# A change to a kernel

A Trainium2 kernel in raw Bass. Each change is traced through the code before it is run; then its result is given, and at the end why.

## The inputs

From the reference program:

~~~python
kernel_name = 'mk_audio_tower_d1_tok_audfeat256_r4_84e5c6'
~~~

The reference program's inputs, by name, type and shape:

~~~text
x: float32 [32, 256, 64]
L0_tok_w: float32 [64]
L0_tok_b: float32 [1]
L0_attn_Wq: float32 [64, 64]
L0_attn_bq: float32 [64]
L0_attn_Wk: float32 [64, 64]
L0_attn_bk: float32 [64]
L0_attn_Wv: float32 [64, 64]
L0_attn_bv: float32 [64]
L0_attn_Wo: float32 [64, 64]
L0_attn_bo: float32 [64]
L0_ffn_gamma: float32 [64]
L0_ffn_beta: float32 [64]
L0_ffn_Wr: float32 [64, 8]
L0_ffn_br: float32 [8]
L0_ffn_W1: float32 [8, 64, 128]
L0_ffn_b1: float32 [8, 128]
L0_ffn_W2: float32 [8, 128, 64]
L0_ffn_b2: float32 [8, 64]
~~~

## The kernel

This version passes the check below. Parts that the changes do not touch are left out, as marked.

~~~python
import concourse.bass as bass
from concourse import mybir
from concourse.alu_op_type import AluOpType as ALU
from contextlib import ExitStack
def audio_tower_kernel(
    nc: bass.Bass,
    x: bass.AP,
    tok_w: bass.AP,
    tok_b: bass.AP,
    Wq: bass.AP,
    bq: bass.AP,
    Wk: bass.AP,
# ... lines 13 to 26 left out
):
# ... lines 28 to 32 left out
    AX = mybir.AxisListType
    B, N, D = x.shape
    S = out.shape[1]
    P = 128
    T = N // P
    R = 2
    Q = S // R
    NE, HID = W1.shape[0], W1.shape[2]
    PAIRS = B // 2
    UNITS = PAIRS // 2
    TT = 2 * T
    G = 2 * R
    C = 2 * S
# ... lines 46 to 53 left out
    with ctx:
        def sb(name, shape, dt=fp32):
            return ctx.enter_context(nc.sbuf_tensor(name, shape, dt))
        def sem(name):
            return ctx.enter_context(nc.semaphore(name))
        ident = sb("ident", [P, P])
# ... lines 60 to 65 left out
        falling = sb("falling", [Q, NE])
# ... lines 67 to 72 left out
        woT = sb("woT", [D, D])
        bqk_col = sb("bqk_col", [P, 1])
        bv_col = sb("bv_col", [D, 1])
        wqk_hi = sb("wqk_hi", [P, 2 * D], fp32r)
        wqk_lo = sb("wqk_lo", [P, 2 * D], fp32r)
        wvx_hi = sb("wvx_hi", [P, VX], fp32r)
        wvx_lo = sb("wvx_lo", [P, VX], fp32r)
# ... lines 80 to 91 stand in the diff
        w1_lo = sb("w1_lo", [P, NE, HID], fp32r)
        b1_nat = sb("b1_nat", [NE, HID])
        b1_T = sb("b1_T", [HID, NE])
        b1_eff = sb("b1_eff", [HID, NE])
        w2_sb = sb("w2_sb", [HID, NE, D])
        b2_nat = sb("b2_nat", [NE, 2 * D])
        b2_col = sb("b2_col", [P, NE])
        pick = sb("pick", [P, NE, 2, D])
        spread = sb("spread", [P, NE, P], fp32r)
        X = sb("X", [P, B * T, D])
        H1 = sb("H1", [Q, PAIRS, G * D])
# ... lines 103 to 135 left out
        rden = sb("rden", [Q, G])
        rden_q = sb("rden_q", [Q, G])
        rden_qk = sb("rden_qk", [Q, G])
        attn = sb("attn", [Q, 2, R, D])
        TU = 2 * G
        usum = sb("usum", [Q, TU])
        umean = sb("umean", [Q, TU])
        uc = sb("uc", [Q, TU, D])
        usq = sb("usq", [Q, TU, D])
        usqsum = sb("usqsum", [Q, TU])
        uvar = sb("uvar", [Q, TU])
        urstd = sb("urstd", [Q, TU])
# ... lines 148 to 154 stand in the diff
        pr1 = sb("pr1", [Q, TU, NE])
        pm1 = sb("pm1", [Q, TU])
        sel1 = sb("sel1", [Q, TU, NE])
        lg2 = sb("lg2", [Q, TU, NE])
        top2 = sb("top2", [Q, TU])
        is2 = sb("is2", [Q, TU, NE])
        pr2 = sb("pr2", [Q, TU, NE])
        pm2 = sb("pm2", [Q, TU])
        sel2 = sb("sel2", [Q, TU, NE])
        gap = sb("gap", [Q, TU])
        tanh = sb("tanh", [Q, TU])
        wt1 = sb("wt1", [Q, TU])
        wt2 = sb("wt2", [Q, TU])
        mix1 = sb("mix1", [Q, TU, NE])
        mix2 = sb("mix2", [Q, TU, NE])
        mix = sb("mix", [Q, TU, NE])
        msplit = sb("msplit", [Q, G, 2, 2, NE], fp32r)
        mT = [sb(f"mT{i}", [P, C], fp32r) for i in range(2)]
        hid = [[sb(f"hid{i}_{c}", [HID, C]) for c in range(2)] for i in range(2)]
        mb = [sb(f"mb{i}", [P, C]) for i in range(2)]
        ye = [sb(f"ye{i}", [P, C]) for i in range(2)]
        acc = [sb(f"acc{i}", [P, C]) for i in range(2)]
        y = sb("y", [Q, PAIRS, G, D])
        PS = [ctx.enter_context(nc.psum_tensor(f"PS{i}", [P, 512], fp32)) for i in range(8)]
        srow = PS[0]
        zT_ps, csum_ps = PS[1][:, 0:C], PS[1][:, C:C + TT]
        qk_ps = PS[2][:, 0:C]
        v_ps = PS[3][0:Q, 0:G * VX]
        S_ps = [PS[4], PS[5]]
        ET_ps = [PS[6], PS[7]]
        OT_ps = PS[6][:, 0:S]
        back_ps = PS[7][0:Q, 0:R * P]
        hid_ps = [[PS[0], PS[1]], [PS[2], PS[3]]]
        y_ps = [PS[4], PS[5]]
        mb_ps = PS[6]
# ... lines 190 to 196 stand in the diff
        pre = sem("pre")
        expneg_ok, sq_ok, rstd_ok, zhi_ok = sem("expneg_ok"), sem("sq_ok"), sem("rstd_ok"), sem("zhi_ok")
        srow_ok = sem("srow_ok")
        CMP = TT
        cmp_ok = sem("cmp_ok")
        csum_ok = sem("csum_ok")
        RANK = 3 + TT
        ranked = sem("ranked")
        scattered = [sem(f"scattered{i}") for i in range(2)]
        h0_in = [sem(f"h0_in{i}") for i in range(2)]
        hb_ok = sem("hb_ok")
        gathered, zT_ok = sem("gathered"), sem("zT_ok")
        qkv_ok, qk_ok, k0_ok, v_ok = sem("qkv_ok"), sem("qk_ok"), sem("k0_ok"), sem("v_ok")
        S_ok, max_ok, exp_ok = sem("S_ok"), sem("max_ok"), sem("exp_ok")
        MAX = 3
        ETp_ok, ET_ok, OTp_ok, OT_ok, back_ok = (
            sem("ETp_ok"), sem("ET_ok"), sem("OTp_ok"), sem("OT_ok"), sem("back_ok"))
        FIN = 5
        h1_ok = sem("h1_ok")
# ... lines 216 to 223 stand in the diff
        hidp_ok, hid_ok, yp_ok, ye_ok, acc_ok = (
            sem("hidp_ok"), sem("hid_ok"), sem("yp_ok"), sem("ye_ok"), sem("acc_ok"))
        backB_ok, y_ok = sem("backB_ok"), sem("y_ok")
        stored = sem("stored")
        block = ctx.enter_context(nc.Block())
        def item(half, j, lag, count):
            m = half + (j - lag) // 2
            n = 2 * half + (j - lag)
            if isinstance(half, int) and not 0 <= n < count:
                return None
            return n, m, (j - lag) % 2
# ... lines 235 to 251 left out
        def first(n, k=1):
            return isinstance(n, int) and n < k
        @block.sync
        def _(sp):
            cuts = [0, 1, 2, 4, PAIRS]
            sp.dma_start(X[:, 0:TT, :], x_tiles[:, 0:TT, :]).then_inc(x_in[0], 16)
            sp.dma_start(w_bc[:, :], tok_w.partition_broadcast(P)).then_inc(cst_in, 16)
            sp.dma_start(b_col[:, :], tok_b.partition_broadcast(P)).then_inc(cst_in, 16)
            sp.dma_start(bo_bc[:, :], bo.partition_broadcast(P)).then_inc(cst_in, 16)
            for i in (1, 2):
                a, b = TT * cuts[i], TT * cuts[i + 1]
                sp.dma_start(X[:, a:b, :], x_tiles[:, a:b, :]).then_inc(x_in[i], 16)
            for i in range(2):
                sp.dma_start(wqk_nat[:, i, :], Wq).then_inc(attn_in, 16)
                sp.dma_start(wqk_nat[:, 2 + i, :], Wk).then_inc(attn_in, 16)
                sp.dma_start(wv_nat[:, i, :], Wv).then_inc(attn_in, 16)
            sp.dma_start(wo_nat[:, :], Wo).then_inc(attn_in, 16)
            sp.dma_start(bqk_col[0:D, :], bq.unsqueeze(1)).then_inc(attn_in, 16)
            sp.dma_start(bqk_col[D:P, :], bk.unsqueeze(1)).then_inc(attn_in, 16)
            sp.dma_start(bv_col[:, :], bv.unsqueeze(1)).then_inc(attn_in, 16)
            sp.dma_start(vbias[:, D:D + 1], bq[0:1].partition_broadcast(Q)).then_inc(attn_in, 16)
            sp.dma_start(vbias[:, D + 1:VX], bk[0:1].partition_broadcast(Q)).then_inc(attn_in, 16)
            a, b = TT * cuts[3], TT * cuts[4]
            sp.dma_start(X[:, a:b, :], x_tiles[:, a:b, :]).then_inc(x_in[3], 16)
# ... lines 276 to 286 stand in the diff
            def step_a(half, j):
                it = item(half, j, 2, PAIRS)
                if it:
                    n, m, i = it
                    sp.wait_ge(scattered[i], 16 * TT * (m + 1))
                    sp.dma_start(H1[:, bass.ds(n, 1), :].rearrange("p a (b f) -> p (a b) f", b=2),
                                 h_rows[:, bass.ds(2 * n, 2), :]).then_inc(h0_in[i], 16)
            run_a(sp, step_a)
            def step_b(half, j):
                it = item(half, j, 3, UNITS)
                if it:
                    n, m, i = it
                    sp.wait_ge(y_ok, n + 1)
# ... lines 300 to 303 left out
            sp.wait_ge(stored, 16 * UNITS)
        @block.gpsimd
        def _(pool):
            pool.memset(ident[:, :], 0.0).then_inc(pool_prep, 1)
            pool.memset(later[:, :], 1.0).then_inc(pool_prep, 1)
            pool.memset(ones_bf[:, :], 1.0).then_inc(pool_prep, 1)
            pool.memset(neg_half[:, :], -0.5).then_inc(pool_prep, 1)
            pool.wait_ge(pool_prep, 4)
            pool.affine_select(out=ident[:, :], in_=ident[:, :], compare_op=ALU.not_equal, fill=1.0,
                               base=0, pattern=[[-1, P]], channel_multiplier=1).then_inc(pool_prep, 1)
            pool.affine_select(out=later[:, :], in_=later[:, :], compare_op=ALU.is_gt, fill=0.0,
                               base=0, pattern=[[1, T * P]], channel_multiplier=-1).then_inc(pool_prep, 1)
            pool.iota(position[:, :], pattern=[[1, R], [R, Q]], base=0, channel_multiplier=0,
                      allow_small_or_imprecise_dtypes=True).then_inc(pool_prep, 1)
            pool.iota(index[:, :], pattern=[[0, 2], [P, T]], base=0, channel_multiplier=1,
                      allow_small_or_imprecise_dtypes=True).then_inc(pool_prep, 1)
            pool.iota(row_index[:, :], pattern=[[N, B], [P, T]], base=0, channel_multiplier=1,
                      allow_small_or_imprecise_dtypes=True).then_inc(pool_prep, 1)
            pool.iota(falling[:, :], pattern=[[-1, NE]], base=NE, channel_multiplier=0,
                      allow_small_or_imprecise_dtypes=True).then_inc(pool_prep, 1)
# ... lines 324 to 331 stand in the diff
                pool.affine_select(out=pick[:, :, :, :], in_=pick[:, :, :, :], compare_op=ALU.not_equal,
                                   fill=1.0, base=-2 * NE * part, pattern=[[-1, NE], [-NE, 2], [0, D]],
                                   channel_multiplier=1).then_inc(pool_prep, 1)
                pool.wait_ge(pool_prep, POOL_PREP - 1 + part)
            pool.wait_ge(cst_in, 16 * N_CST)
            def step_a(half, j):
                send = item(half, j, 1, PAIRS)
                if send:
                    pool.wait_ge(ranked, RANK * send[0] + 3)
                    pool.wait_ge(hb_ok, send[0] + 1)
                    if not first(send[0], 2):
                        pool.wait_ge(h0_in[send[2]], 16 * send[1])
                it = item(half, j, 0, PAIRS)
                if it:
# ... lines 346 to 349 left out
                    pool.tensor_tensor(hb[i][:, :, :], h[i][:, :, :], bo_bc[:, None, :].to_broadcast([P, TT, D]),
                                       ALU.add).then_inc(hb_ok, 1)
# ... lines 352 to 361 left out
            def step_b(half, j):
                norm_, main = item(half, j, 0, UNITS), item(half, j, 2, UNITS)
                for e in range(1, NE):
                    if main:
                        n, m, i = main
                        pool.wait_ge(ye_ok, NE * n + e + 1)
                        if e > 1:
# ... lines 369 to 375 stand in the diff
            run_b(pool, step_b)
        @block.scalar
        def _(act):
            act.wait_ge(pe_prep, 1)
            act.activation(wqk_hi[:, :], PS[0][:, 0:2 * D], ACT.Copy).then_inc(act_prep, 1)
            act.activation(woT[:, :], PS[1][0:D, 0:D], ACT.Copy).then_inc(act_prep, 1)
            act.wait_ge(pe_prep, 2)
            act.activation(wvx_hi[:, 0:D], PS[2][:, 0:D], ACT.Copy).then_inc(act_prep, 1)
            act.activation(wvx_hi[:, D:VX], PS[0][:, 0:D + 1:D], ACT.Copy).then_inc(act_prep, 1)
            act.activation(vbias[:, 0:D], PS[2][0:Q, D:2 * D], ACT.Copy).then_inc(act_prep, 1)
# ... lines 386 to 393 stand in the diff
                it = item(half, j, 4, PAIRS)
                if it:
                    n, m, i = it
                    for b in range(2):
                        act.wait_ge(ETp_ok, 2 * n + b + 1)
                        if not first(n):
                            act.wait_ge(OTp_ok, n)
                        act.activation(ET[b][:, :], ET_ps[b][0:Q, 0:R * S], ACT.Copy).then_inc(ET_ok, 1)
                it = item(half, j, 0, PAIRS)
# ... lines 403 to 407 left out
                if it:
# ... lines 409 to 412 left out
                    act.activation(zT[i][:, :], zT_ps, ACT.Copy).then_inc(zT_ok, 1)
# ... lines 414 to 426 left out
                if it:
                    n, m, i = it
                    act.wait_ge(pre, PRE * n + 9)
                    act.activation(sq[:, :, :], hc[:, :, :], ACT.Square).then_inc(sq_ok, 1)
                it = item(half, j, 2, PAIRS)
                if it:
# ... lines 433 to 437 left out
                    act.activation(qk[i][:, :], qk_ps, ACT.Identity, bias=bqk_col[:, 0:1]).then_inc(qk_ok, 1)
                it = item(half, j, 4, PAIRS)
                if it:
                    n, m, i = it
                    act.wait_ge(OTp_ok, n + 1)
                    if not first(n):
                        act.wait_ge(back_ok, n)
                    act.activation(OT[:, :], OT_ps, ACT.Copy).then_inc(OT_ok, 1)
                it = item(half, j, 0, PAIRS)
                if it:
                    n, m, i = it
                    act.wait_ge(pre, PRE * n + 12)
                    if not first(n, 2):
# ... lines 451 to 474 stand in the diff
                                act.wait_ge(yp_ok, k - 1)
                            act.activation(hid[e % 2][c][:, :], hid_ps[e % 2][c][:, 0:C], ACT.Gelu,
                                           bias=b1_eff[:, e:e + 1]).then_inc(hid_ok, 1)
                    if prep and e < 2:
# ... lines 479 to 499 stand in the diff
            pe.wait_ge(pool_prep, 5)
            pe.wait_ge(attn_in, 16 * N_ATTN)
            pe.transpose(PS[0][:, 0:D], wqk_nat[:, 0:2, :].rearrange("o c d -> o (c d)"), ident[0:D, 0:D])
            pe.transpose(PS[0][:, D:2 * D], wqk_nat[:, 2:4, :].rearrange("o c d -> o (c d)"), ident[0:D, 0:D])
            pe.transpose(PS[1][0:D, 0:D], wo_nat[:, :], ident[0:D, 0:D]).then_inc(pe_prep, 1)
            pe.wait_ge(act_prep, 2)
            pe.matmul(PS[2][:, 0:D], wv_nat[:, :, :].rearrange("o c d -> o (c d)"), woT[:, :], start=True, stop=True)
            pe.matmul(PS[2][0:Q, D:2 * D], bv_col[:, 0:1].to_broadcast([D, Q]), woT[:, :],
                      start=True, stop=True).then_inc(pe_prep, 1)
            pe.wait_ge(ffn_in, 16 * N_FFN)
# ... lines 510 to 516 stand in the diff
            pe.wait_ge(act_prep, 5)
            pe.wait_ge(dve_prep, DVE_PREP_PSUM)
            def step_a(half, j):
                it = item(half, j, 1, PAIRS)
                if it:
                    n, m, i = it
                    pe.wait_ge(pre, PRE * n + 3)
                    if not first(n):
                        pe.wait_ge(cmp_ok, CMP * n)
                    for t in range(TT):
                        last = pe.transpose(srow[:, t * P:(t + 1) * P],
                                            score[i][:, t:t + 1].to_broadcast([P, P]), ident[:, :])
# ... lines 529 to 595 left out
                if it:
# ... lines 597 to 603 left out
                    for g in range(G):
                        for w in (wvx_hi, wvx_lo):
                            last = pe.matmul(v_ps[:, g * VX:(g + 1) * VX], zT[i][:, g * Q:(g + 1) * Q], w[:, :],
                                             start=(w is wvx_hi), stop=(w is wvx_lo))
                    last.then_inc(qkv_ok, 1)
                it = item(half, j, 4, PAIRS)
                if it:
                    n, m, i = it
                    pe.wait_ge(OT_ok, n + 1)
                    pe.wait_ge(ET_ok, 2 * (n + 1))
                    for r in range(R):
                        last = pe.transpose(back_ps[:, r * P:(r + 1) * P], OT[:, r * Q:(r + 1) * Q], ident[:, :])
                    last.then_inc(back_ok, 1)
            run_a(pe, step_a)
            pe.wait_ge(h1_ok, FIN * PAIRS)
# ... lines 619 to 635 stand in the diff
                            for c in range(2):
                                last = pe.matmul(hid_ps[e % 2][c][:, 0:C], w[:, e, :], uT[i][c][:, :],
# ... lines 638 to 649 stand in the diff
                                             hid[f % 2][c][:, :], start=True, stop=True)
                        last.then_inc(yp_ok, 1)
                    if prep and e < 2:
                        n, m, i = prep
                        if e == 0:
                            pe.wait_ge(ln, LN * (n + 1))
                            if not first(n):
                                pe.wait_ge(mT_ok, n)
                        else:
                            pe.wait_ge(uT_ok, 2 * n + 1)
                        for g in range(G):
                            last = pe.transpose(aux_ps[:, g * Q:(g + 1) * Q],
# ... lines 662 to 669 stand in the diff
                        for g in range(G):
# ... lines 671 to 703 stand in the diff
            dve.wait_ge(act_prep, 5)
            dve.tensor_tensor(wqk_lo[:, :], PS[0][:, 0:2 * D], wqk_hi[:, :], ALU.subtract).then_inc(dve_prep, 1)
            dve.tensor_tensor(wvx_lo[:, 0:D], PS[2][:, 0:D], wvx_hi[:, 0:D], ALU.subtract).then_inc(dve_prep, 1)
            dve.tensor_tensor(wvx_lo[:, D:VX], PS[0][:, 0:D + 1:D], wvx_hi[:, D:VX], ALU.subtract)\
                .then_inc(dve_prep, 1)
            dve.wait_ge(ffn_in, 16 * N_FFN)
# ... lines 710 to 728 stand in the diff
                if isinstance(n, int) and n < 3:
                    dve.wait_ge(x_in[n], 16)
                Xn = X[:, bass.ds(TT * n, TT), :]
                dve.tensor_tensor(xw[:, :].rearrange("p (t d) -> p t d", d=D), Xn,
                                  w_bc[:, None, :].to_broadcast([P, TT, D]), ALU.mult).then_inc(pre, 1)
                dve.wait_ge(pre, PRE * n + 1)
                dve.tensor_reduce(ssum[:, :], xw[:, :].rearrange("p (t d) -> p t d", d=D), AX.X, ALU.add)\
                    .then_inc(pre, 1)
                dve.wait_ge(pre, PRE * n + 2)
                dve.tensor_scalar(score[i][:, :], ssum[:, :], b_col[:, 0:1], None, ALU.add).then_inc(pre, 1)
            def pre_gate(it):
                n, m, i = it
                Xn = X[:, bass.ds(TT * n, TT), :]
                dve.wait_ge(expneg_ok, n + 1)
                dve.tensor_scalar(gate1[:, :], expneg[:, :], 1.0, None, ALU.add).then_inc(pre, 1)
# ... lines 744 to 751 left out
                dve.tensor_reduce(hsum[:, :], h[i][:, :, :], AX.X, ALU.add).then_inc(pre, 1)
                dve.wait_ge(pre, PRE * n + 7)
                dve.tensor_scalar(hmean[:, :], hsum[:, :], 1.0 / D, None, ALU.mult).then_inc(pre, 1)
                dve.wait_ge(pre, PRE * n + 8)
                dve.tensor_tensor(hc[:, :, :], h[i][:, :, :], hmean[:, :, None].to_broadcast([P, TT, D]),
                                  ALU.subtract).then_inc(pre, 1)
            def pre_var(it):
                n, m, i = it
                dve.wait_ge(sq_ok, n + 1)
                dve.tensor_reduce(sqsum[:, :], sq[:, :, :], AX.X, ALU.add).then_inc(pre, 1)
                dve.wait_ge(pre, PRE * n + 10)
                dve.tensor_scalar(hvar[:, :], sqsum[:, :], 1.0 / D, EPS, ALU.mult, ALU.add).then_inc(pre, 1)
# ... lines 764 to 785 left out
            def make_onehot(it):
# ... lines 787 to 789 left out
                dve.tensor_tensor(ahead[:, :], rowsum[:, :], csum_ps, ALU.subtract).then_inc(ranked, 1)
# ... lines 791 to 796 left out
                dve.tensor_tensor(rank[:, :], ahead[:, :], index[:, :], ALU.add).then_inc(ranked, 1)
# ... lines 798 to 801 left out
            def row_max(it):
# ... lines 803 to 811 left out
                dve.tensor_scalar(nmax[i][:, :], smax[:, :], -SCALE, None, ALU.mult).then_inc(max_ok, 1)
            def kv_out(it):
# ... lines 814 to 817 left out
                dve.tensor_tensor(v[i][:, :, :], v_ps.rearrange("p (g c) -> p g c", g=G),
                                  vbias[:, None, :].to_broadcast([Q, G, VX]), ALU.add).then_inc(v_ok, 1)
# ... lines 820 to 823 left out
            def residual(it):
# ... lines 825 to 829 left out
                dve.scalar_tensor_tensor(out=rden_q[:, :], in0=v[i][:, :, D], scalar=0.0, in1=rden[:, :],
                                         op0=ALU.not_equal, op1=ALU.mult).then_inc(h1_ok, 1)
                dve.wait_ge(h1_ok, FIN * n + 2)
                dve.scalar_tensor_tensor(out=rden_qk[:, :], in0=v[i][:, :, D + 1], scalar=0.0, in1=rden_q[:, :],
                                         op0=ALU.not_equal, op1=ALU.mult).then_inc(h1_ok, 1)
# ... lines 835 to 855 left out
            dve.wait_ge(pool_prep, POOL_PREP)
            run_a(dve, step_a)
            def norm(it, part):
                n, m, i = it
                rows = H1[:, bass.ds(2 * n, 2), :].rearrange("p c (g d) -> p (c g) d", d=D)
                if part == 0:
                    dve.tensor_reduce(usum[:, :], rows, AX.X, ALU.add).then_inc(ln, 1)
                    dve.wait_ge(ln, LN * n + 1)
                    dve.tensor_scalar(umean[:, :], usum[:, :], 1.0 / D, None, ALU.mult).then_inc(ln, 1)
                    dve.wait_ge(ln, LN * n + 2)
                    dve.tensor_tensor(uc[:, :, :], rows, umean[:, :, None].to_broadcast([Q, TU, D]), ALU.subtract)\
                        .then_inc(ln, 1)
                if part == 1:
                    dve.wait_ge(usq_ok, n + 1)
                    dve.tensor_reduce(usqsum[:, :], usq[:, :, :], AX.X, ALU.add).then_inc(ln, 1)
                    dve.wait_ge(ln, LN * n + 4)
                    dve.tensor_scalar(uvar[:, :], usqsum[:, :], (1.0 + EPS) / D, EPS * EPS, ALU.mult, ALU.add)\
                        .then_inc(ln, 1)
                if part == 2:
# ... lines 875 to 942 stand in the diff
                    last.then_inc(top, 1)
            def step_b(half, j):
                nxt, prep, main, fin = (item(half, j, lag, UNITS) for lag in range(4))
                for e in range(NE):
                    if main:
                        n, m, i = main
                        k = NE * n + e
                        dve.wait_ge(yp_ok, k + 1)
                        dve.wait_ge(mb_ok, k + 1)
                        if e == 0:
                            if not first(n, 2):
                                dve.wait_ge(backB_ok, n - 1)
                        elif not first(n) or e > 2:
                            dve.wait_ge(acc_ok, (NE - 1) * n + max(e - 2, 0))
# ... lines 957 to 971 stand in the diff
                            last = dve.tensor_tensor(
                                y[:, bass.ds(2 * n + c, 1), :, :].rearrange("p a g d -> p (a g) d"), aux_ps[0:Q, :].rearrange("p (g c d) -> p c g d", g=G, c=2)[:, c],
# ... lines 974 to 983 stand in the diff
KEPT = 0.8
def kernel(**inputs):
    import numpy as _np
    import concourse.bacc as _bacc
    from concourse import mybir as _mybir
    from concourse.bass_utils import run_bass_kernel_spmd as _run
# ... lines 990 to 1000 left out
~~~

## The check

Each version is built for the chip and then run in the instruction-level simulator with its race detector on. The run must end, and the outputs must be finite and agree with the reference within bounds. A version can fail by a data race, a semaphore race, a deadlock, NaN or inf, wrong values, a read of memory that it has not written, or a refusal by the build. The simulator fills memory that was never written with NaN and refuses most reads of bytes that still belong to an earlier tile. The race detector takes semaphore waits and drains, with what follows from them, as order. Queue order serves between TensorE's matmuls and transposes, except in the row-tile case below; on another engine it does not order a compute instruction's write after an earlier compute instruction's read, whatever the distance. It also counts as data races, when nothing orders them, two engines on one PSUM bank and 32-partition quadrant, reads included; two matmuls from different row tiles of one tiling mode into one bank and quadrant; and two Pool instructions in which different Q7 cores both read or both write the same 16 partitions, the cores being counted from each operand's start partition. A wait on an engine's compute instruction covers its earlier compute instructions. Most reads of SBUF or PSUM bytes last written under another tensor's name are refused, padding included.

## Change 1, to the kernel above

~~~diff
--- before.py
+++ after.py
@@ -80,12 +80,11 @@
         vbias = sb("vbias", [Q, VX])
         gamma_col = sb("gamma_col", [P, 1])
         beta_col = sb("beta_col", [D, 1])
-        wr_raw = sb("wr_raw", [P, 2, NE])
+        wr_raw = sb("wr_raw", [P, NE])
         wr_g = sb("wr_g", [P, NE])
-        wr_hi = sb("wr_hi", [P, 2, 2 * NE], fp32r)
-        wr_lo = sb("wr_lo", [P, 2, 2 * NE], fp32r)
-        br_col = sb("br_col", [2 * NE, 1])
-        br_eff = sb("br_eff", [2 * NE, 1])
+        wr_split = sb("wr_split", [P, 2, NE], fp32r)
+        br_bc = sb("br_bc", [Q, NE])
+        br_eff = sb("br_eff", [Q, NE])
         w1_raw = sb("w1_raw", [P, NE, HID])
         w1_g = sb("w1_g", [P, NE, HID])
         w1_hi = sb("w1_hi", [P, NE, HID], fp32r)
@@ -148,7 +147,7 @@
         uz = sb("uz", [Q, TU, D])
         usplit = sb("usplit", [Q, TU, 2, D], fp32r)
         uT = [[sb(f"uT{i}_{c}", [P, C], fp32r) for c in range(2)] for i in range(2)]
-        lgT = sb("lgT", [2 * NE, C])
+        lg_hi = sb("lg_hi", [Q, TU, NE])
         lg = sb("lg", [Q, TU, NE])
         top1 = sb("top1", [Q, TU])
         is1 = sb("is1", [Q, TU, NE])
@@ -190,7 +189,7 @@
         aux_ps = PS[7]
         x_in = [sem(f"x_in{i}") for i in range(4)]
         cst_in, attn_in, ffn_in, w1_in = sem("cst_in"), sem("attn_in"), sem("ffn_in"), sem("w1_in")
-        N_CST, N_ATTN, N_FFN, N_W1 = 3, 12, 12, 2
+        N_CST, N_ATTN, N_FFN, N_W1 = 3, 12, 9, 2
         pool_prep, pool_cst, pe_prep, act_prep, dve_prep = (
             sem("pool_prep"), sem("pool_cst"), sem("pe_prep"), sem("act_prep"), sem("dve_prep"))
         PRE = 13
@@ -216,8 +215,8 @@
         LN = 7
         ln, usq_ok, urstd_ok, uhi_ok = sem("ln"), sem("usq_ok"), sem("urstd_ok"), sem("uhi_ok")
         uTp_ok, uT_ok = sem("uTp_ok"), sem("uT_ok")
-        lgTp_ok, lgT_ok, lgp_ok = sem("lgTp_ok"), sem("lgT_ok"), sem("lgp_ok")
-        TOP = 20
+        lgp_ok = sem("lgp_ok")
+        TOP = 23
         top, tanh_ok = sem("top"), sem("tanh_ok")
         mTp_ok, mT_ok = sem("mTp_ok"), sem("mT_ok")
         mbp_ok, mb_ok = sem("mbp_ok"), sem("mb_ok")
@@ -276,11 +275,10 @@
             for i in range(2):
                 rows = slice(i * D, (i + 1) * D)
                 sp.dma_start(gamma_col[rows, :], gamma.unsqueeze(1)).then_inc(ffn_in, 16)
-                sp.dma_start(wr_raw[rows, 0, :], Wr).then_inc(ffn_in, 16)
-                sp.dma_start(wr_raw[rows, 1, :], Wr).then_inc(ffn_in, 16)
-                sp.dma_start(br_col[i * NE:(i + 1) * NE, :], br.unsqueeze(1)).then_inc(ffn_in, 16)
+                sp.dma_start(wr_raw[rows, :], Wr).then_inc(ffn_in, 16)
                 sp.dma_start(b2_nat[:, i * D:(i + 1) * D], b2).then_inc(ffn_in, 16)
                 sp.dma_start(w1_raw[rows, :, :], W1.rearrange("e d h -> d e h")).then_inc(w1_in, 16)
+            sp.dma_start(br_bc[:, :], br.partition_broadcast(Q)).then_inc(ffn_in, 16)
             sp.dma_start(beta_col[:, :], beta.unsqueeze(1)).then_inc(ffn_in, 16)
             sp.dma_start(b1_nat[:, :], b1).then_inc(ffn_in, 16)
             sp.dma_start(w2_sb[:, :, :], W2.rearrange("e h d -> h e d")).then_inc(w1_in, 16)
@@ -324,8 +322,6 @@
             for i in range(2):
                 pool.memset(k0[i][:, :], 0.0).then_inc(pool_prep, 1)
                 pool.memset(mT[i][:, :].bitcast(fp32), 0.0).then_inc(pool_prep, 1)
-            pool.memset(wr_hi[:, :, :].bitcast(fp32), 0.0).then_inc(pool_prep, 1)
-            pool.memset(wr_lo[:, :, :].bitcast(fp32), 0.0).then_inc(pool_prep, 1)
             pool.memset(pick[:, :, :, :], 0.0).then_inc(pool_prep, 1)
             pool.wait_ge(pool_prep, POOL_PREP - 2)
             for part in range(2):
@@ -369,7 +365,7 @@
                             pool.wait_ge(acc_ok, (NE - 1) * n + e - 1)
                         pool.tensor_tensor(acc[i][:, :], acc[i][:, :], ye[e % 2][:, :], ALU.add)\
                             .then_inc(acc_ok, 1)
-                    if norm_ and e == 6:
+                    if norm_ and e == 2:
                         pool.wait_ge(ln, LN * norm_[0] + 5)
                         pool.tensor_tensor(urstd[:, :], uvar[:, :], neg_half[0:Q, 0:TU], ALU.pow)\
                             .then_inc(urstd_ok, 1)
@@ -386,8 +382,7 @@
             act.wait_ge(dve_prep, 5)
             act.activation(w1_hi[:, :, :], w1_g[:, :, :], ACT.Copy).then_inc(act_prep, 1)
             act.wait_ge(pool_prep, POOL_PREP)
-            for c in range(2):
-                act.activation(wr_hi[:, c, NE * c:NE * (c + 1)], wr_g[:, :], ACT.Copy).then_inc(act_prep, 1)
+            act.activation(wr_split[:, 0, :], wr_g[:, :], ACT.Copy).then_inc(act_prep, 1)
             act.activation(spread[:, :, :], pick[:, :, :, :].rearrange("p e c d -> p e (c d)"), ACT.Copy)\
                 .then_inc(act_prep, 1)
             def step_a(half, j):
@@ -451,24 +446,27 @@
                         act.wait_ge(gathered, n - 1)
                     act.activation(zsplit[i][:, :, 0, :], z[:, :, :], ACT.Copy).then_inc(zhi_ok, 1)
             run_a(act, step_a)
-            def ln_act(it):
-                n, m, i = it
-                act.wait_ge(ln, LN * n + 3)
-                act.activation(usq[:, :, :], uc[:, :, :], ACT.Square).then_inc(usq_ok, 1)
-                act.wait_ge(ln, LN * n + 6)
-                if not first(n):
-                    act.wait_ge(uTp_ok, 2 * n)
-                act.activation(usplit[:, :, 0, :], uz[:, :, :], ACT.Copy).then_inc(uhi_ok, 1)
+            def mix_out(it, e):
+                n, m, i = it
+                k = NE * n + e
+                act.wait_ge(mbp_ok, k + 1)
+                if not first(n) or e >= 2:
+                    act.wait_ge(ye_ok, k - 1)
+                act.activation(mb[e % 2][:, :], mb_ps[:, 0:C], ACT.Copy).then_inc(mb_ok, 1)
             def step_b(half, j):
-                nxt, prep, main = (item(half, j, lag, UNITS) for lag in range(3))
+                nxt, prep, main, prev = (item(half, j, lag, UNITS) for lag in range(4))
                 for e in range(NE):
+                    if main and e >= 1:
+                        mix_out(main, e - 1)
+                    if prev and e == 0:
+                        mix_out(prev, NE - 1)
+                    if main and e == 0:
+                        n, m, i = main
+                        act.wait_ge(mTp_ok, n + 1)
+                        act.activation(mT[i][0:4 * NE, :], aux_ps[0:4 * NE, 0:C], ACT.Copy).then_inc(mT_ok, 1)
                     if main:
                         n, m, i = main
                         k = NE * n + e
-                        act.wait_ge(mbp_ok, k + 1)
-                        if not first(n) or e >= 2:
-                            act.wait_ge(ye_ok, k - 1)
-                        act.activation(mb[e % 2][:, :], mb_ps[:, 0:C], ACT.Copy).then_inc(mb_ok, 1)
                         for c in range(2):
                             act.wait_ge(hidp_ok, 2 * k + c + 1)
                             if not first(n) or e >= 2:
@@ -479,21 +477,20 @@
                         n, m, i = prep
                         act.wait_ge(uTp_ok, 2 * n + e + 1)
                         act.activation(uT[i][e][:, :], aux_ps[:, 0:C], ACT.Copy).then_inc(uT_ok, 1)
-                    if prep and e == 3:
-                        n, m, i = prep
-                        act.wait_ge(lgTp_ok, n + 1)
-                        act.activation(lgT[:, :], aux_ps[0:2 * NE, 0:C], ACT.Identity,
-                                       bias=br_eff[:, 0:1]).then_inc(lgT_ok, 1)
+                    if nxt and e == 2:
+                        n, m, i = nxt
+                        act.wait_ge(ln, LN * n + 3)
+                        act.activation(usq[:, :, :], uc[:, :, :], ACT.Square).then_inc(usq_ok, 1)
                     if prep and e == 5:
                         n, m, i = prep
-                        act.wait_ge(top, TOP * n + 12)
+                        act.wait_ge(top, TOP * n + 15)
                         act.activation(tanh[:, :], gap[:, :], ACT.Tanh, scale=0.5).then_inc(tanh_ok, 1)
-                    if nxt and e == 6:
-                        ln_act(nxt)
-                    if prep and e == 7:
-                        n, m, i = prep
-                        act.wait_ge(mTp_ok, n + 1)
-                        act.activation(mT[i][0:4 * NE, :], aux_ps[0:4 * NE, 0:C], ACT.Copy).then_inc(mT_ok, 1)
+                    if nxt and e == 5:
+                        n, m, i = nxt
+                        act.wait_ge(ln, LN * n + 6)
+                        if not first(n):
+                            act.wait_ge(uTp_ok, 2 * n)
+                        act.activation(usplit[:, :, 0, :], uz[:, :, :], ACT.Copy).then_inc(uhi_ok, 1)
             run_b(act, step_b)
         @block.tensor
         def _(pe):
@@ -510,7 +507,7 @@
             pe.wait_ge(w1_in, 16 * (N_W1 + 1))
             for e in range(NE):
                 pe.matmul(PS[3][:, e:e + 1], w1_raw[0:D, e, :], beta_col[:, :], start=True, stop=True)
-            pe.matmul(PS[3][0:2 * NE, 32:33], wr_raw[0:D, :, :].rearrange("d c e -> d (c e)"), beta_col[:, :],
+            pe.matmul(PS[3][0:Q, 3 * NE:4 * NE], beta_col[:, 0:1].to_broadcast([D, Q]), wr_raw[0:D, :],
                       start=True, stop=True)
             pe.transpose(PS[3][:, NE:2 * NE], b1_nat[:, :], ident[0:NE, 0:NE])
             pe.transpose(PS[3][:, 2 * NE:3 * NE], b2_nat[:, :], ident[0:NE, 0:NE]).then_inc(pe_prep, 1)
@@ -619,17 +616,31 @@
             pe.wait_ge(act_prep, ACT_PREP)
             pe.wait_ge(dve_prep, DVE_PREP)
             def step_b(half, j):
-                prep, main, fin = (item(half, j, lag, UNITS) for lag in range(1, 4))
-                for e in range(NE + 1):
-                    if main and e < NE:
+                prep, main, prev = (item(half, j, lag, UNITS) for lag in range(1, 4))
+                for e in range(NE):
+                    late, f = (main, e - 1) if e else (prev, NE - 1)
+                    if late:
+                        n, m, i = late
+                        k = NE * n + f
+                        if not first(n) or f:
+                            pe.wait_ge(mb_ok, k)
+                        pe.matmul(mb_ps[:, 0:C], spread[:, f, :], mT[i][:, :], start=True, stop=True)\
+                            .then_inc(mbp_ok, 1)
+                    if main and e == 0:
+                        n, m, i = main
+                        pe.wait_ge(top, TOP * (n + 1))
+                        if not first(n, 2):
+                            pe.wait_ge(y_ok, n - 1)
+                        pe.wait_ge(uT_ok, 2 * (n + 1))
+                        for g in range(G):
+                            last = pe.transpose(
+                                aux_ps[0:4 * NE, g * Q:(g + 1) * Q],
+                                msplit[:, g, :, :, :].rearrange("p a c e -> p (a c e)").bitcast(fp32),
+                                ident[0:Q, 0:Q])
+                        last.then_inc(mTp_ok, 1)
+                    if main:
                         n, m, i = main
                         k = NE * n + e
-                        if e == 0:
-                            pe.wait_ge(mT_ok, n + 1)
-                        if not first(n) or e:
-                            pe.wait_ge(mb_ok, k)
-                        pe.matmul(mb_ps[:, 0:C], spread[:, e, :], mT[i][:, :], start=True, stop=True)\
-                            .then_inc(mbp_ok, 1)
                         if not first(n) or e >= 2:
                             pe.wait_ge(hid_ok, 2 * (k - 1))
                         for w in (w1_hi, w1_lo):
@@ -638,12 +649,25 @@
                                                  start=(w is w1_hi), stop=(w is w1_lo))
                                 if w is w1_lo:
                                     last.then_inc(hidp_ok, 1)
-                    if main and e >= 1:
-                        n, m, i = main
-                        f = e - 1
+                    if prep and 2 <= e < 4:
+                        n, m, i = prep
+                        c = e - 2
+                        pe.wait_ge(uT_ok, 2 * n + c + 1)
+                        if main:
+                            if not first(main[0]) or f >= 2:
+                                pe.wait_ge(ye_ok, NE * main[0] + f - 1)
+                        for g in range(G):
+                            last = pe.matmul(y_ps[f % 2][0:Q, C + 2 * NE * g:C + 2 * NE * (g + 1)],
+                                             uT[i][c][:, g * Q:(g + 1) * Q],
+                                             wr_split[:, :, :].rearrange("p a e -> p (a e)"), start=True, stop=True)
+                        last.then_inc(lgp_ok, 1)
+                    if late:
+                        n, m, i = late
                         k = NE * n + f
                         if not first(n) or f >= 2:
                             pe.wait_ge(ye_ok, k - 1)
+                        if prep and 4 <= e < 6:
+                            pe.wait_ge(top, TOP * prep[0] + 2 * (e - 3))
                         for c in range(2):
                             pe.wait_ge(hid_ok, 2 * k + c + 1)
                             last = pe.matmul(y_ps[f % 2][c * D:(c + 1) * D, 0:C], w2_sb[:, f, :],
@@ -662,8 +686,8 @@
                                                 usplit[:, G * e + g, :, :].rearrange("p c d -> p (c d)").bitcast(fp32),
                                                 ident[0:Q, 0:Q])
                         last.then_inc(uTp_ok, 1)
-                    if fin and e == 2:
-                        n, m, i = fin
+                    if prev and e == 3:
+                        n, m, i = prev
                         pe.wait_ge(acc_ok, (NE - 1) * (n + 1))
                         if prep:
                             pe.wait_ge(uT_ok, 2 * (prep[0] + 1))
@@ -671,33 +695,6 @@
                             last = pe.transpose(aux_ps[0:Q, g * P:(g + 1) * P], acc[i][:, g * Q:(g + 1) * Q],
                                                 ident[:, :])
                         last.then_inc(backB_ok, 1)
-                    if prep and e == 3:
-                        n, m, i = prep
-                        pe.wait_ge(uT_ok, 2 * (n + 1))
-                        if fin:
-                            pe.wait_ge(y_ok, fin[0] + 1)
-                        for w in (wr_hi, wr_lo):
-                            for c in range(2):
-                                last = pe.matmul(aux_ps[0:2 * NE, 0:C], w[:, c, :], uT[i][c][:, :],
-                                                 start=(w is wr_hi and c == 0), stop=(w is wr_lo and c == 1))
-                        last.then_inc(lgTp_ok, 1)
-                    if prep and e == 4:
-                        n, m, i = prep
-                        pe.wait_ge(lgT_ok, n + 1)
-                        for g in range(G):
-                            last = pe.matmul(aux_ps[0:Q, g * 2 * NE:(g + 1) * 2 * NE],
-                                             lgT[:, g * Q:(g + 1) * Q], ident[0:2 * NE, 0:2 * NE],
-                                             start=True, stop=True)
-                        last.then_inc(lgp_ok, 1)
-                    if prep and e == 7:
-                        n, m, i = prep
-                        pe.wait_ge(top, TOP * (n + 1))
-                        for g in range(G):
-                            last = pe.transpose(
-                                aux_ps[0:4 * NE, g * Q:(g + 1) * Q],
-                                msplit[:, g, :, :, :].rearrange("p a c e -> p (a c e)").bitcast(fp32),
-                                ident[0:Q, 0:Q])
-                        last.then_inc(mTp_ok, 1)
             run_b(pe, step_b)
         @block.vector
         def _(dve):
@@ -710,19 +707,16 @@
             dve.wait_ge(w1_in, 16 * (N_W1 + 1))
             dve.tensor_scalar(w1_g[:, :, :], w1_raw[:, :, :], gamma_col[:, 0:1], None, ALU.mult)\
                 .then_inc(dve_prep, 1)
-            dve.tensor_scalar(wr_g[:, :], wr_raw[:, 0, :], gamma_col[:, 0:1], None, ALU.mult).then_inc(dve_prep, 1)
+            dve.tensor_scalar(wr_g[:, :], wr_raw[:, :], gamma_col[:, 0:1], None, ALU.mult).then_inc(dve_prep, 1)
             dve.wait_ge(pe_prep, 3)
             dve.tensor_copy(b1_T[:, :], PS[3][:, NE:2 * NE]).then_inc(dve_prep, 1)
             dve.tensor_copy(b2_col[:, :], PS[3][:, 2 * NE:3 * NE]).then_inc(dve_prep, 1)
             dve.wait_ge(dve_prep, 6)
             dve.tensor_tensor(b1_eff[:, :], PS[3][:, 0:NE], b1_T[:, :], ALU.add).then_inc(dve_prep, 1)
-            dve.tensor_tensor(br_eff[:, :], PS[3][0:2 * NE, 32:33], br_col[:, :], ALU.add).then_inc(dve_prep, 1)
+            dve.tensor_tensor(br_eff[:, :], PS[3][0:Q, 3 * NE:4 * NE], br_bc[:, :], ALU.add).then_inc(dve_prep, 1)
             dve.wait_ge(act_prep, ACT_PREP)
             dve.tensor_tensor(w1_lo[:, :, :], w1_g[:, :, :], w1_hi[:, :, :], ALU.subtract).then_inc(dve_prep, 1)
-            for c in range(2):
-                cols = slice(NE * c, NE * (c + 1))
-                dve.tensor_tensor(wr_lo[:, c, cols], wr_g[:, :], wr_hi[:, c, cols], ALU.subtract)\
-                    .then_inc(dve_prep, 1)
+            dve.tensor_tensor(wr_split[:, 1, :], wr_g[:, :], wr_split[:, 0, :], ALU.subtract).then_inc(dve_prep, 1)
             dve.wait_ge(cst_in, 16 * N_CST)
             def pre_score(it):
                 n, m, i = it
@@ -875,68 +869,65 @@
                     dve.wait_ge(urstd_ok, n + 1)
                     dve.tensor_tensor(uz[:, :, :], uc[:, :, :], urstd[:, :, None].to_broadcast([Q, TU, D]),
                                       ALU.mult).then_inc(ln, 1)
+                if part == 3:
                     dve.wait_ge(uhi_ok, n + 1)
                     dve.tensor_tensor(usplit[:, :, 1, :], uz[:, :, :], usplit[:, :, 0, :], ALU.subtract)\
                         .then_inc(ln, 1)
-            def first_top(k0_, n, src, top_, is_, pr_, pm_, sel_):
-                def bc(a):
-                    return a[:, :, None].to_broadcast([Q, TU, NE])
+            def largest(done, src, top_, is_, pr_, pm_):
                 dve.tensor_reduce(top_[:, :], src[:, :, :], AX.X, ALU.max).then_inc(top, 1)
-                dve.wait_ge(top, TOP * n + k0_ + 1)
-                dve.tensor_tensor(is_[:, :, :], src[:, :, :], bc(top_), ALU.is_equal).then_inc(top, 1)
-                dve.wait_ge(top, TOP * n + k0_ + 2)
+                dve.wait_ge(top, done + 1)
+                dve.tensor_tensor(is_[:, :, :], src[:, :, :], top_[:, :, None].to_broadcast([Q, TU, NE]),
+                                  ALU.is_equal).then_inc(top, 1)
+                dve.wait_ge(top, done + 2)
                 dve.tensor_tensor(pr_[:, :, :], is_[:, :, :], falling[:, None, :].to_broadcast([Q, TU, NE]),
                                   ALU.mult).then_inc(top, 1)
-                dve.wait_ge(top, TOP * n + k0_ + 3)
+                dve.wait_ge(top, done + 3)
                 dve.tensor_reduce(pm_[:, :], pr_[:, :, :], AX.X, ALU.max).then_inc(top, 1)
-                dve.wait_ge(top, TOP * n + k0_ + 4)
-                dve.tensor_tensor(sel_[:, :, :], pr_[:, :, :], bc(pm_), ALU.is_equal).then_inc(top, 1)
-                dve.wait_ge(top, TOP * n + k0_ + 5)
             def route(it, part):
                 n, m, i = it
                 def bc(a):
                     return a[:, :, None].to_broadcast([Q, TU, NE])
                 def flat(a):
                     return a[:, :, :].rearrange("p g e -> p (g e)")
-                if part == 0:
-                    dve.wait_ge(lgp_ok, n + 1)
-                    for c in range(2):
-                        last = dve.tensor_copy(
-                            lg[:, G * c:G * (c + 1), :],
-                            aux_ps[0:Q, 0:TU * NE].rearrange("p (g c e) -> p c g e", g=G, c=2)[:, c, :, :])
-                    last.then_inc(top, 1)
-                    dve.wait_ge(top, TOP * n + 1)
-                    first_top(1, n, lg, top1, is1, pr1, pm1, sel1)
+                if part < 2:
+                    tiles = slice(G * part, G * (part + 1))
+                    parts = y_ps[1 - part][0:Q, C:C + 2 * NE * G].rearrange("p (g a e) -> p g a e", g=G, a=2)
+                    dve.wait_ge(lgp_ok, 2 * n + part + 1)
+                    dve.tensor_tensor(lg_hi[:, tiles, :], parts[:, :, 0, :],
+                                      br_eff[:, None, :].to_broadcast([Q, G, NE]), ALU.add).then_inc(top, 1)
+                    dve.wait_ge(top, TOP * n + 2 * part + 1)
+                    dve.tensor_tensor(lg[:, tiles, :], parts[:, :, 1, :], lg_hi[:, tiles, :], ALU.add)\
+                        .then_inc(top, 1)
+                if part == 2:
+                    dve.wait_ge(top, TOP * n + 4)
+                    largest(TOP * n + 4, lg, top1, is1, pr1, pm1)
+                    dve.wait_ge(top, TOP * n + 8)
+                    dve.tensor_tensor(sel1[:, :, :], pr1[:, :, :], bc(pm1), ALU.is_equal).then_inc(top, 1)
+                    dve.wait_ge(top, TOP * n + 9)
                     dve.scalar_tensor_tensor(out=flat(lg2), in0=flat(sel1), scalar=-3e38, in1=flat(lg),
                                              op0=ALU.mult, op1=ALU.add).then_inc(top, 1)
-                    dve.wait_ge(top, TOP * n + 7)
-                    dve.tensor_reduce(top2[:, :], lg2[:, :, :], AX.X, ALU.max).then_inc(top, 1)
-                    dve.wait_ge(top, TOP * n + 8)
-                    dve.tensor_tensor(is2[:, :, :], lg2[:, :, :], bc(top2), ALU.is_equal).then_inc(top, 1)
-                    dve.wait_ge(top, TOP * n + 9)
-                    dve.tensor_tensor(pr2[:, :, :], is2[:, :, :], falling[:, None, :].to_broadcast([Q, TU, NE]),
-                                      ALU.mult).then_inc(top, 1)
+                if part == 3:
                     dve.wait_ge(top, TOP * n + 10)
-                    dve.tensor_reduce(pm2[:, :], pr2[:, :, :], AX.X, ALU.max).then_inc(top, 1)
+                    largest(TOP * n + 10, lg2, top2, is2, pr2, pm2)
                     dve.tensor_tensor(gap[:, :], top1[:, :], top2[:, :], ALU.subtract).then_inc(top, 1)
-                    dve.wait_ge(top, TOP * n + 12)
+                    dve.wait_ge(top, TOP * n + 15)
                     dve.tensor_tensor(sel2[:, :, :], pr2[:, :, :], bc(pm2), ALU.is_equal).then_inc(top, 1)
-                if part == 1:
+                if part == 4:
                     dve.wait_ge(tanh_ok, n + 1)
                     dve.tensor_scalar(wt1[:, :], tanh[:, :], 0.5, 0.5, ALU.mult, ALU.add).then_inc(top, 1)
                     dve.tensor_scalar(wt2[:, :], tanh[:, :], -0.5, 0.5, ALU.mult, ALU.add).then_inc(top, 1)
-                    dve.wait_ge(top, TOP * n + 15)
+                    dve.wait_ge(top, TOP * n + 18)
                     dve.tensor_tensor(mix1[:, :, :], sel1[:, :, :], bc(wt1), ALU.mult).then_inc(top, 1)
                     dve.tensor_tensor(mix2[:, :, :], sel2[:, :, :], bc(wt2), ALU.mult).then_inc(top, 1)
-                    dve.wait_ge(top, TOP * n + 17)
+                    dve.wait_ge(top, TOP * n + 20)
                     dve.tensor_tensor(mix[:, :, :], mix1[:, :, :], mix2[:, :, :], ALU.add).then_inc(top, 1)
-                    dve.wait_ge(top, TOP * n + 18)
+                    dve.wait_ge(top, TOP * n + 21)
                     if not first(n):
                         dve.wait_ge(mTp_ok, n)
                     for c in range(2):
                         last = dve.tensor_copy(msplit[:, :, 0, c, :], mix[:, G * c:G * (c + 1), :])
                     last.then_inc(top, 1)
-                    dve.wait_ge(top, TOP * n + 19)
+                    dve.wait_ge(top, TOP * n + 22)
                     for c in range(2):
                         last = dve.tensor_tensor(msplit[:, :, 1, c, :], mix[:, G * c:G * (c + 1), :],
                                                  msplit[:, :, 0, c, :], ALU.subtract)
@@ -957,15 +948,13 @@
                         dst = ye[e % 2] if e else acc[i]
                         dve.scalar_tensor_tensor(out=dst[:, :], in0=y_ps[e % 2][:, 0:C], scalar=b2_col[:, e:e + 1],
                                                  in1=mb[e % 2][:, :], op0=ALU.add, op1=ALU.mult).then_inc(ye_ok, 1)
-                    if prep and e == 4:
-                        route(prep, 0)
-                    if prep and e == 5:
-                        route(prep, 1)
-                    if nxt and e == 6:
-                        norm(nxt, 0)
-                        norm(nxt, 1)
-                        norm(nxt, 2)
-                    if fin and e == 1:
+                    if prep and 1 <= e < 5:
+                        route(prep, e - 1)
+                    if nxt and e in (0, 2, 4, 6):
+                        norm(nxt, e // 2)
+                    if prep and e == 6:
+                        route(prep, 4)
+                    if fin and e == 3:
                         n, m, i = fin
                         dve.wait_ge(backB_ok, n + 1)
                         for c in range(2):
@@ -974,10 +963,10 @@
                                 H1[:, bass.ds(2 * n + c, 1), :].rearrange("p a (g d) -> p (a g) d", d=D), ALU.add)
                         last.then_inc(y_ok, 1)
             run_b(dve, step_b)
-POOL_PREP = 10 + 4 + 3 + 2
-ACT_PREP = 9
+POOL_PREP = 10 + 4 + 1 + 2
+ACT_PREP = 8
 DVE_PREP_PSUM = 9
-DVE_PREP = 12
+DVE_PREP = 11
 _INS = ['x', 'L0_tok_w', 'L0_tok_b', 'L0_attn_Wq', 'L0_attn_bq', 'L0_attn_Wk', 'L0_attn_bk', 'L0_attn_Wv',
         'L0_attn_bv', 'L0_attn_Wo', 'L0_attn_bo', 'L0_ffn_gamma', 'L0_ffn_beta', 'L0_ffn_Wr', 'L0_ffn_br',
         'L0_ffn_W1', 'L0_ffn_b1', 'L0_ffn_W2', 'L0_ffn_b2']
~~~

### Trace

1. Hunks in order.
 - Tiles: `wr_raw` loses a dim, `wr_hi`/`wr_lo` become `wr_split`, `br_bc` [Q, NE] is new, and `br_eff` becomes [Q, NE]. `lgT` becomes `lg_hi`.
 - `N_FFN` 12 to 9; `TOP` 20 to 23; `lgTp_ok` and `lgT_ok` are gone.
 - Sync loads `wr_raw` and `br_bc`. Pool loses two memsets and moves `urstd` to e == 2.
 - ACT: one `wr_split` copy, a new `mix_out` one trip late, the `mT` copy moved to main e == 0, `usq` at e == 2, `usplit` at e == 5.
 - PE: new bias matmul in PS[3]; `mb_ps` matmul one trip late; `msplit` transposes at main e == 0; logits into columns from C of PS[4]/PS[5]; backB at e == 3; old router blocks removed.
 - DVE: prep, `norm` in four parts, `route` in five, `fin` at e == 3.
 - Constants `POOL_PREP`, `ACT_PREP`, `DVE_PREP`.

2. Preparation counts. `ffn_in`: gamma, Wr and b2 twice make 6, plus br, beta and b1 make 9, equal to `N_FFN`. `act_prep`: 2 + 3, then w1_hi 6, wr_split 7, spread 8. `dve_prep`: 3, w1_g 4, wr_g 5, b1_T 6, b2_col 7, b1_eff 8, br_eff 9, w1_lo 10, wr_split 11. Pool drops two increments and its constant drops two. All agree.

3. Router values. Rows of `uT` hold the hi and lo halves of u, and `wr_raw` holds Wr in both partition halves, so one K = 128 matmul gives (hi+lo) times each of the two `wr_split` columns. DVE adds `br_eff` to part 0 and then part 1. The bias matmul broadcasts beta as stationary operand, giving beta@Wr on Q rows in columns 3*NE:4*NE, clear of the b1 and b2 columns. Both halves of `wr_split` are written by ACT and DVE before PE's `DVE_PREP` wait. Values hold.

4. `top` counts for a unit: parts 0 and 1 give 4; part 2 gives 5 to 8 in `largest`, sel1 9, lg2 10; part 3 gives 11 to 14, gap 15, sel2 16; part 4 gives 17, 18, 19, 20, mix 21, msplit 22 and 23. The waits 15, 18, 20, 21, 22 and `TOP` fit. ACT's tanh waits for 15, which is gap.

5. Could logits collide in PS[4]/PS[5]? At e = 2, f = 1, PE writes y_ps[1] after `ye_ok` >= 8n, which covers DVE's read of k = 8n-1. DVE reads them through `y_ps[1 - part]`, part 0, behind `lgp_ok`. The next TensorE write to y_ps[1] is f = 3 at e = 4, behind `top` >= TOP*prep + 2. For y_ps[0] it is f = 4 at e = 5, behind +4. The groups are start and stop in themselves, so cleared written-bits cost nothing. Closed.

6. Could the moved blocks deadlock? DVE at e needs ACT's `mix_out` at e+1. ACT at e = 5 runs `mix_out(main, 4)` first, then tanh waits on DVE e = 4 and `usplit` waits on ln 6, also DVE e = 4. DVE e = 6 needs `uhi_ok`, given at ACT e = 5. `urstd` by Pool at e = 2 needs ln 5 from DVE e = 2. DVE e = 7 needs PE's next step at e = 0, whose first block gives f = 7's mb; the following `top` >= TOP*(n+1) wait is met by DVE e = 6. No cycle appears.

7. PS[7] reuse. At main e = 0 the `msplit` transposes wait for `y_ok` >= n-1 and `uT_ok` >= 2(n+1), so the old readers are done. The u transposes that follow at prep e = 0 wait `mT_ok` >= prep n, which is main's copy. backB at e = 3 follows late f = 1, whose `hid_ok` wait covers gelus that ACT issued after the `mT` copy. Per the check, a wait on an engine's compute instruction covers its earlier compute instructions.

8. Who orders ACT's `mT[i]` write before PE's reading matmul? The removed lines held `if e == 0: pe.wait_ge(mT_ok, n + 1)`. The new matmul `pe.matmul(mb_ps[:, 0:C], spread[:, f, :], mT[i][:, :], ...)` for f = 0 runs at e = 1 after only `pe.wait_ge(mb_ok, k)` with k = 8n. A middle trip, main n with prep n+1: PE's e = 0 prep block runs `pe.wait_ge(mT_ok, n)` with prep's index, hence main's copy. That comes before e = 1, so the order holds there.

9. The trip with main = UNITS-1: prep is item UNITS, and `item` returns None for an integer n outside count. The whole `if prep and e < 2` block is skipped, its `mT_ok` wait included. The other PE waits up to the e = 1 matmul are these, with n = UNITS-1:
 - e = 0, late prev: `mb_ok` >= 8n-1; later `hid_ok` up to 16n and `ye_ok` >= 8n-2.
 - e = 0, main: `top`, `y_ok`, `uT_ok`, and `hid_ok` >= 2(8n-1).
 - e = 1: `mb_ok` >= 8n.
 ACT's order at e = 0 is `mix_out(prev, 7)`, which brings `mb_ok` to 8n, then the `mT` copy, then the gelus bringing `hid_ok` to 16n+1 and 16n+2. Every wait listed is met by ACT work issued before the `mT` copy.

10. Does another engine close it indirectly? The copy signals only `mT_ok`; its later ACT neighbours signal `hid_ok` above 16n, and none is awaited before the matmul. DVE's `top`, `y_ok` and `ye_ok` values used here predate the copy too, since the copy itself waits for PE's `mTp_ok` of the same e = 0. The Trainium skill's architecture page says engines run in parallel and are ordered only through semaphores. So the ACT write to `mT[i][0:4*NE]` and the TensorE read are unordered. The body of `run_b` is left out, but it must run this last main step without prep, and `item` drops out-of-range units for integer halves.

11. Weighing: counts, logits and slots close, and no deadlock or build fault was found. The missing `mT_ok` order in the final main trip exists on every schedule, and a detector that goes by semaphores sees it whichever side wins; a stale mix could also give wrong values, but the race is met first. The forecast is a data race on `mT`.

Verdict before the run: it fails with a data race (chance of passing: 8 in 100).

### Result

The version failed with a data race.

~~~text
RaceCondition: Single-core race (core 0)
WRITE(mT1) without proper synchronization with prior op READ(mT1) which is PE instruction #1269, but this WRITE is only synchronized with PE instructions through #1262.
Prior Instruction I-3085 :  PE Matmult wait:S[mb_ok]>=56 out=[dt.float32@PS6_set:[[512, 128], [1, 408]]] in=[dt.float32r@mT1_set:[[408, 128], [1, 408]], dt.float32r@spread_set:[[1024, 128], [1, 128]]] start_tensor_calc=True stop_tensor_calc=True tile_size=(128, 128) tile_position=(0, 0)  update:S[mbp_ok]++1
Current Instruction I-1553 : ACT Activation wait:S[mTp_ok]>=8 out=[dt.float32r@mT1_set:[[408, 32], [1, 408]]] in=[dt.float32@PS7_set:[[512, 32], [1, 408]], 0, 1, 0] func=ActivationFunctionType.Copy  update:S[mT_ok]++1
~~~

## Trying a fix

Steps 8 to 10 found this fault. `mb_ok` >= 56 marks unit 7, `f == 0`; `mTp_ok` >= 8 marks ACT's copy of unit 7 into `mT1`. PE #1269 read before it, unordered. The repair can supply `mT_ok` >= n + 1 at that matmul, with or without `prep`.

~~~diff
--- before.py
+++ after.py
@@ -623,4 +623,6 @@
                         n, m, i = late
                         k = NE * n + f
+                        if f == 0:
+                            pe.wait_ge(mT_ok, n + 1)
                         if not first(n) or f:
                             pe.wait_ge(mb_ok, k)
~~~

At e = 1 PE now waits for main's own copy before the first read of `mT[i]`, and later `f` follow in queue order. ACT makes that copy at e = 0, after `mTp_ok` from PE's e = 0 block, so no cycle arises and no count changes. The final `backB` step stays covered through `acc_ok` and DVE's earlier read. A second fault hidden in the closing trips, or behind left-out `run_b`, is the remaining risk, and a small one. Chance of passing: 91 in 100.

The patched version passed the check.

The run confirms that the added wait closes the race and brings no deadlock or further fault in the simulator; the patched version was not run on a chip. The patch cures the fault and keeps the change. Where `prep` exists, PE has already waited for the same count, so it adds order only in the last main trip. The same wait in the `main` block, after the `msplit` transposes, would hold back the `hid_ps` matmuls at e = 0 too.

## Why change 1 failed

A read of what another engine's compute instruction writes must be ordered after that write, for example by a wait on a count signalled by that instruction or by a later compute instruction of the same engine, or by a chain of such waits; the Trainium skill's architecture page has engines ordered only through semaphores. Before the change `pe.wait_ge(mT_ok, n + 1)` at main e == 0 did this, whether or not `prep` existed. A chip could read `mT1` before or during the copy, taking old mixing weights left by unit 5; not run.

The trace in hindsight. The forecast was right, and steps 8 to 10 decided it.

Step 5 is false where it says "The next TensorE write to y_ps[1] is f = 3 at e = 4", and where it says of y_ps[0] "it is f = 4 at e = 5". The late block writes f = 1 into y_ps[1] in the same e = 2, and f = 2 into y_ps[0] at e = 3, with no `top` wait. DVE stays clear because it waits for `yp_ok` >= k + 1 at e = 1 and e = 2 before `route(prep, e - 1)` reads.

Step 9 says too much in "Every wait listed is met by ACT work": `top`, `y_ok` and `ye_ok` are signalled by DVE, and step 10 is what covers them. Step 10 rests in part on the left-out body of `run_b`. The pass of the patched version settles the doubts about counts, slots and deadlock for the simulator.

To carry over. When a change drops a semaphore wait in front of a read, check that some other order still covers the read on every trip. If the wait said to replace it sits under another pipeline stage's condition, trace the trips where that stage is None, the last one included.
